# Edge-attention graph layer with node update and four-hop diffusion over sorted edges

A Trainium2 kernel in raw Bass, and a series of changes to it. Each change is traced through the code, then its result is given.

The first block sorts edge codes, builds row tables and prepares weights; the second runs 49 steps of 512 edges, gathering node rows, computing attention and scatter-adding sums into `agg`. The third block walks `NCH + 1` = 66 node chunks to fill `x1`, and then the vector engine builds the edge weights `wt` and the reciprocal normalisers `inv`. Four hops follow, each with `NB` = 49 trips of `B` = 8 columns: gather rows, multiply by `wt`, run a running sum along columns, scale by `inv`, and store to `u[h]`, a total, or both. A matmul with `chain` carries sums across partitions, and a last block forms the normalised output. Engines run their own instruction streams, and explicit semaphore counts order the hand-overs of SBUF, PSUM and DRAM data within a block.

## The inputs

The reference program's inputs, by name, type and shape:

~~~text
x: float32 [50000, 128]
src: int32 [25000]
dst: int32 [25000]
edge_attr3_4x1: float32 [25000, 4, 1]
edge_attr_70: float32 [25000, 70]
L0_gnn_Wf: float32 [449, 128]
L0_gnn_bf: float32 [128]
L0_gnn_Wq: float32 [128, 128]
L0_gnn_Wk: float32 [128, 128]
L0_gnn_Wa: float32 [128, 1]
L0_gnn_Wu: float32 [128, 128]
L0_gnn_bu: float32 [128]
~~~

## The kernel

This version passes the check below. Parts that the changes do not touch are left out, as marked.

~~~python
from contextlib import ExitStack
import concourse.bass as bass
from concourse import mybir
F32 = mybir.dt.float32
F16 = mybir.dt.float16
I32 = mybir.dt.int32
ALU = mybir.AluOpType
ACT = mybir.ActivationFunctionType
N = 50000
E = 25000
D = 128
H = 4
HF = D // H
EF = 65
Q = 4
ST = Q * 128
NS = -(-E // ST)
NT = NS * Q
NP = NT * 128
HALF = NT // 2
TAIL = E - (NT - 1) * 128
ZP, ZR = 96, 11
ROWS = NS * ZP * ZR
assert ROWS >= N + ST
AW = D + 4
XW = D + 1
EPS = 1e-5
C = 392
M = 128 * C
XROW = M
ZROW = M + 128
UR = ZROW + 8
B = 8
NB = C // B
SN = 512
SHIFT = 15
BIAS = 256
EP, EC = 125, 200
PAD_CODE = (N + BIAS) << SHIFT
PAD = 2.0 ** ((PAD_CODE >> 23) - 127) * (1 + (PAD_CODE & 0x7FFFFF) / 2.0 ** 23)
HI = 98
HG = 4
NHG = 2 * EC // HG
R = 6
NCH = (N // 128) // R
NMAIN = NCH * R * 128
NREST = N - NMAIN
FLIPS = {k: 2 if k == 9 else 1 for k in range(1, 17)}
def sort_before(k):
    return 1 + sum(FLIPS[i] + 2 * i + (2 if i >= 10 else 0) for i in range(1, k))
def build(nc, x, src, dst, e_in, ea_in, Wf, bf, Wq, Wk, Wa, Wu, bu, out):
    key_rows = nc.dram_tensor("key_rows", (NP,), I32).ap()
    agg = nc.dram_tensor("agg", (ROWS, AW), F32).ap()
    x1 = nc.dram_tensor("x1", (N, XW), F32).ap()
    edge_d = nc.dram_tensor("edge_d", (E, 8), F32).ap()
    sorted_d = nc.dram_tensor("sorted_d", (128 * SN,), F32).ap()
    row_of = nc.dram_tensor("row_of", (HI * 512,), I32).ap()
    u = [nc.dram_tensor(f"u{i}", (UR, D), F32).ap() for i in range(3)]
    total = [nc.dram_tensor(f"total{i}", (UR, D), F32).ap() for i in range(3)]
    with ExitStack() as ctx:
        def sb(name, shape, dt=F32, stage=None):
            return (stage or ctx).enter_context(nc.sbuf_tensor(name, shape, dt))
        def sem(name):
            return ctx.enter_context(nc.semaphore(name))
        bank = [ctx.enter_context(nc.psum_tensor(f"bank{i}", [128, 512], F32)) for i in range(8)]
        ident = sb("ident", [128, 128])
        pos = sb("pos", [128, ST])
        part = sb("part", [128, Q])
        after = sb("after", [128, 128])
        ones = sb("ones", [128, ST])
        first_row = sb("first_row", [128, 128])
        eps_t = sb("eps_t", [128, 1])
        key = sb("key", [128, 2 * NT])
        node_idx = sb("node_idx", [128, 2 * NT], I32)
        spare = sb("spare", [128, Q])
        before = sb("before", [128, Q, ST])
        attr = [sb(f"attr{i}", [128, Q, EF + 1]) for i in range(3)]
        za = [sb(f"za{i}", [128, Q, AW]) for i in range(2)]
        junk = sb("junk", [128, Q, ST])
        keyf = sb("keyf", [128, C])
        edge_id = sb("edge_id", [128, C], I32)
        cont = sb("cont", [128, C])
        in_first = sb("in_first", [128, C])
        is_end = sb("is_end", [128, C])
        first_idx = sb("first_idx", [128, 1], I32)
        chain = sb("chain", [128, 128])
        far_i = sb("far_i", [128, C], I32)
        far_row = sb("far_row", [128, C], I32)
        wt = sb("wt", [128, C, H])
        inv = sb("inv", [128, C, H])
        inv_first = sb("inv_first", [128, H])
        cross_sum = sb("cross_sum", [128, D])
        fin_idx = sb("fin_idx", [128, NCH * R], I32)
        fin_rest = sb("fin_rest", [NREST, 1], I32)
        w_attr = sb("w_attr", [EF + 1, D])
        w_src = sb("w_src", [128, 2, D])
        w_dst = sb("w_dst", [128, D])
        wu = sb("wu", [128, D])
        bu4 = sb("bu4", [128, 4, D])
        held = ctx.enter_context(ExitStack())
        pos_i = sb("pos_i", [128, ST], I32, held)
        part_i = sb("part_i", [128, Q], I32, held)
# ... lines 103 to 145 left out
        def sorted_rows(at):
            return sorted_d[at:at + M].rearrange("(p c) -> p c", c=C)
        with nc.Block() as block:
            @block.gpsimd
            def _(g):
                g.iota(id_i[:, :, :], [[0, 2], [1, EC]], base=0, channel_multiplier=EC).then_inc(iota_done, 1)
                g.iota(pos_i[:, :], [[1, ST]], base=0, channel_multiplier=0).then_inc(iota_done, 1)
                g.iota(part_i[:, :], [[128, Q]], base=0, channel_multiplier=1).then_inc(iota_done, 1)
                for d in range(2):
                    g.iota(rows_i[:, d, 1, :], [[1, 128]], base=N + (Q - 1) * 128,
                           channel_multiplier=0).then_inc(pads_set, 1)
            @block.sync
            def _(sp):
# ... lines 159 to 177 left out
                for i in range(4):
                    sp.dma_start(bu4[:, i, :], bu.rearrange("(o n) -> o n", o=1).to_broadcast([128, D])
                                 ).then_inc(w_in, 16)
                sp.wait_ge(edge_zero, 1)
# ... lines 182 to 186 left out
                                 rows_i[:, 0, h, :]).then_inc(key_rows_out, 16)
                sp.wait_ge(e_in_sem, 16)
                sp.wait_ge(edge_set, 1)
                sp.dma_start(edge_d.rearrange("(p c) w -> p (c w)", c=EC),
                             edge_t[:, :, :].rearrange("p c w -> p (c w)")).then_inc(edge_out, 16)
                sp.wait_ge(srt_set, sort_before(17))
                sp.dma_start(sorted_d[0:128 * SN].rearrange("(p c) -> p c", c=SN), srt[0][:, :]
                             ).then_inc(srt_out, 16)
                sp.wait_ge(srt_out, 16)
                sp.dma_start(code[:, :], sorted_rows(0).bitcast(I32)).then_inc(code_in, 16)
                sp.wait_ge(row_set, 1)
                sp.dma_start(row_of.rearrange("(p c) -> p c", c=512), row_i[:, :]).then_inc(row_out, 16)
                sp.wait_ge(row_out, 16)
                sp.dma_start(fin_idx[:, :], row_of[0:NMAIN].rearrange("(p k) -> p k", p=128)).then_inc(row_out, 16)
                sp.dma_start(fin_rest[:, :], row_of[NMAIN:N].rearrange("(p o) -> p o", o=1)).then_inc(row_out, 16)
                sp.wait_ge(row_out, 16 * 3)
                sp.wait_ge(edge_out, 16)
                sp.wait_ge(key_rows_out, 32)
                sp.wait_ge(code_in, 16)
            @block.scalar
            def _(act):
                act.wait_ge(zero_set, 1)
                for s in range(NS):
                    act.dma_start(agg[s * ZP * ZR:(s + 1) * ZP * ZR, :].rearrange("(p r) w -> p (r w)", p=ZP),
                                  zero[:, :]).then_inc(agg_zeroed, 16)
                for t in (*u, total[2]):
                    act.dma_start(t[ZROW:UR, :], zero[0:UR - ZROW, 0:D]).then_inc(agg_zeroed, 16)
                act.wait_ge(agg_zeroed, (NS + 4) * 16)
            @block.tensor
            def _(pe):
                pe.wait_ge(rows_f_set, 1)
                pe.wait_ge(const_set, 2)
                for i in range(4):
                    t = pe.transpose(bank[0][:, i * HALF:(i + 1) * HALF], rows_f[:, i, :], ident[0:HALF, 0:HALF])
                t.then_inc(key_t_done, 1)
                pe.wait_ge(w_in, 176)
                pe.transpose(bank[1][:, 0:128], wqk[:, 0, :], ident[:, :])
                pe.transpose(bank[1][:, 128:256], wqk[:, 1, :], ident[:, :]).then_inc(w_t, 1)
                pe.wait_ge(w_tc, 2)
                pe.matmul(bank[2][:, 0:128], wqk_t[:, 0, :], wqk_t[:, 1, :], start=True, stop=True).then_inc(w_m, 1)
                def turn(of, to, n):
                    pe.wait_ge(srt_set, n)
                    for i in range(4):
                        c = slice(i * 128, (i + 1) * 128)
                        t = pe.transpose(to[:, c], of[:, c], ident[:, :])
                    t.then_inc(srt_turned, 1)
                for k in range(10, 17):
                    a = sum(i + (2 if i >= 10 else 0) for i in range(1, k)) % 2
                    turn(srt[a], bank[3], sort_before(k) + FLIPS[k])
                    turn(srt[(a + 1 + k - 9) % 2], bank[4], sort_before(k) + FLIPS[k] + 1 + 2 * (k - 9))
                for n in range(NHG):
                    pe.wait_ge(hot_set, n + 1)
                    for i in range(HG):
                        t = pe.matmul(bank[5][0:HI, :], hot_hi[n % 2][:, i, :], hot_lo[n % 2][:, i, :],
                                      start=(n == 0 and i == 0), stop=(n == NHG - 1 and i == HG - 1))
                    t.then_inc(counted, 1)
                pe.wait_ge(cnt_set, 2)
                pe.matmul(bank[6][0:HI, 0:1], after[0:HI, 0:HI], row_sum[:, :], start=True, stop=True
                          ).then_inc(base_done, 1)
                pe.wait_ge(dec_set, 3)
                pe.transpose(bank[7][:, 0:128], key0[:, :], ident[:, :]).then_inc(key0_done, 1)
            @block.vector
            def _(v):
# ... lines 250 to 297 left out
                v.wait_ge(key_t_done, 1)
                v.tensor_copy(key[:, :], bank[0][:, 0:2 * NT]).then_inc(key_set, 1)
                v.wait_ge(w_in, 176)
                v.tensor_tensor(w_src[:, 0, :], w_raw[:, 0, :], w_raw[:, 2, :], ALU.add).then_inc(w_set, 1)
                v.tensor_tensor(w_dst[:, :], w_raw[:, 1, :], w_raw[:, 2, :], ALU.subtract).then_inc(w_set, 1)
                v.wait_ge(w_t, 1)
                v.tensor_copy(wqk_t[:, 0, :], bank[1][:, 0:128]).then_inc(w_tc, 1)
                v.tensor_scalar(wqk_t[:, 1, :], bank[1][:, 128:256], wa[:, 0:1], float(D) ** -0.5,
                                ALU.mult, ALU.mult).then_inc(w_tc, 1)
# ... lines 307 to 309 left out
                v.wait_ge(w_m, 1)
                v.tensor_copy(w_src[:, 1, :], bank[2][:, 0:128]).then_inc(w_set, 1)
                n, turned, a = 1, 0, 0
                def compare(a, s, n):
# ... lines 314 to 319 left out
                for k in range(1, 17):
# ... lines 321 to 338 left out
                    if k >= 10:
                        turned += 1
                        v.wait_ge(srt_turned, turned)
                        a = 1 - a
                        v.tensor_copy(srt[a][:, :], bank[3][:, :]).then_inc(srt_set, 1)
                        n += 1
                        for j in range(k - 1, 8, -1):
# ... lines 346 to 349 left out
                        a = 1 - a
                        v.tensor_copy(srt[a][:, :], bank[4][:, :]).then_inc(srt_set, 1)
                        n += 1
                    for j in range(min(k - 1, 8), -1, -1):
# ... lines 354 to 366 left out
                v.wait_ge(counted, NHG)
                v.tensor_copy(cnt[:, :], bank[5][0:HI, :]).then_inc(cnt_set, 1)
                v.wait_ge(cnt_set, 1)
                v.tensor_reduce(row_sum[:, :], cnt[:, :], mybir.AxisListType.X, ALU.add).then_inc(cnt_set, 1)
                v.wait_ge(base_done, 1)
                v.tensor_copy(base_sb[:, :], bank[6][0:HI, 0:1]).then_inc(cnt_set, 1)
                v.wait_ge(cnt_set, 3)
                v.tensor_tensor_scan(cum[:, :], ones[0:HI, :], cnt[:, :], base_sb[:, 0:1], ALU.mult, ALU.add
# ... lines 375 to 405 left out
                v.wait_ge(cnt_set, 19)
                v.tensor_tensor(row_i[:, :], span_f[:, 0, :], span_r[:, 1, :], ALU.add).then_inc(row_set, 1)
                v.wait_ge(code_in, 16)
                v.tensor_scalar(edge_id[:, :], code[:, :], (1 << SHIFT) - 1, None, ALU.bitwise_and).then_inc(dec_set, 1)
# ... lines 410 to 459 left out
        with nc.Block() as block:
            @block.sync
            def _(sp):
                for s in range(NS):
                    t, par = s % 3, s % 2
                    if s >= 3:
                        sp.wait_ge(turned, s - 2)
                        sp.wait_ge(mask_set, s - 2)
                    if s == NS - 1:
                        sp.dma_start(attr[t][:, 0:Q - 1, 0:EF],
                                     ea_in[s * ST:s * ST + (Q - 1) * 128, 0:EF]
                                     .rearrange("(j p) f -> p j f", p=128)).then_inc(attr_in[t], 16)
                        sp.dma_start(attr[t][:, Q - 1, 0:EF], ea_in[0:128, 0:EF]).then_inc(attr_in[t], 16)
                        sp.wait_ge(attr_in[t], s // 3 * 16 + 32)
                        sp.dma_start(attr[t][0:TAIL, Q - 1, 0:EF], ea_in[E - TAIL:E, 0:EF]).then_inc(attr_in[t], 16)
                    else:
                        sp.dma_start(attr[t][:, :, 0:EF], ea_in[s * ST:(s + 1) * ST, 0:EF]
                                     .rearrange("(j p) f -> p j f", p=128)).then_inc(attr_in[t], 16)
                    if s >= 2:
                        sp.wait_ge(same_set, s - 1)
                        sp.wait_ge(n_earlier, s - 1)
                    sp.dma_start(key_row[par][:, :], key_rows[s * ST:(s + 1) * ST]
                                 .rearrange("(o n) -> o n", o=1).to_broadcast([128, ST])).then_inc(row_in[par], 16)
            @block.gpsimd
            def _(g):
                def scatter(s):
                    g.wait_ge(sc_done, s + 1)
                    g.wait_ge(r_copied, s + 1)
                    if s >= 1:
                        g.wait_ge(scat[(s - 1) % 2], ((s - 1) // 2 + 1) * 64)
                    for j in range(Q):
                        g.indirect_dma_start(agg[:, :], bass.IndirectOffsetOnAxis(
                            ap=sc_idx[:, s * Q + j:s * Q + j + 1], axis=0),
                            summed[s % 2][:, j, :], None, compute_op=ALU.add).then_inc(scat[s % 2], 16)
                for s in range(NS):
                    if s >= 3:
                        g.wait_ge(turned, s - 2)
                    for j in range(Q):
                        g.indirect_dma_start(xs[s % 3][:, j, :], None, x[:, :], bass.IndirectOffsetOnAxis(
                            ap=node_idx[:, s * Q + j:s * Q + j + 1], axis=0)).then_inc(x_in[s % 3], 16)
                    for j in range(Q):
                        c = NT + s * Q + j
                        g.indirect_dma_start(xd[s % 3][:, j, :], None, x[:, :], bass.IndirectOffsetOnAxis(
                            ap=node_idx[:, c:c + 1], axis=0)).then_inc(x_in[s % 3], 16)
                    if s >= 2:
                        scatter(s - 2)
                for s in (NS - 2, NS - 1):
                    scatter(s)
                for i in range(2):
                    g.wait_ge(scat[i], (NS + 1 - i) // 2 * 64)
            @block.tensor
            def _(pe):
# ... lines 512 to 522 left out
                for s in range(NS):
                    i = s % 3
                    pe.wait_ge(x_in[i], (s // 3 + 1) * 128)
                    pe.wait_ge(attr_in[i], s // 3 * 16 + (48 if s == NS - 1 else 16))
                    for j in range(Q):
                        c = slice(j * 128, (j + 1) * 128)
# ... lines 529 to 546 left out
            def _(act):
                def copy_sums(s):
                    act.wait_ge(r_done, s + 1)
                    if s >= 2:
                        act.wait_ge(scat[s % 2], s // 2 * 64)
                    act.copy(summed[s % 2][:, 0:2, :], r_bank[0][:, 0:2 * AW].rearrange("p (j w) -> p j w", j=2)
                             ).then_inc(half_copied, 1)
                    act.wait_ge(half_copied, s + 1)
                    act.copy(summed[s % 2][:, 2:4, :], r_bank[1][:, 0:2 * AW].rearrange("p (j w) -> p j w", j=2)
                             ).then_inc(r_copied, 1)
                for s in range(NS):
                    act.wait_ge(turned, s + 1)
                    if s >= 1:
                        act.wait_ge(mm_done, s)
                    act.copy(xs_t[:, :], t_src[:, :]).then_inc(turned_sb, 1)
                    act.copy(xd_t[:, :], t_dst[:, :]).then_inc(turned_sb, 1)
                    act.copy(attr_t[:, :], t_attr[0:EF + 1, :]).then_inc(turned_sb, 1)
                    act.wait_ge(neg_set, s + 1)
                    act.activation(ex[:, :], neg[:, :], ACT.Exp).then_inc(ex_set, 1)
                    if s >= 1:
                        copy_sums(s - 1)
                    act.wait_ge(logit_set, s * Q + Q)
                    act.activation(att[:, :], logit[:, :], ACT.Tanh).then_inc(att_set, 1)
                    act.wait_ge(att_set, s + 1)
                    act.activation(exp_att[:, :], att[:, :], ACT.Exp).then_inc(exp_set, 1)
                copy_sums(NS - 1)
            @block.vector
            def _(v):
                for s in range(NS):
                    i, par = s % 3, s % 2
                    tile = slice(s * Q, (s + 1) * Q)
                    v.wait_ge(attr_in[i], s // 3 * 16 + (48 if s == NS - 1 else 16))
                    v.tensor_scalar(mask[:, :], attr[i][:, :, 0], 8.0, None, ALU.is_lt).then_inc(mask_set, 1)
                    v.wait_ge(row_in[par], s // 2 * 16 + 16)
# ... lines 581 to 641 left out
        def shape(s):
            return (NREST, 1) if s == NCH else (128, R)
# ... lines 644 to 648 left out
        def norm_sems(tag):
            return (*(sem(tag + n) for n in ("res_set", "stat_set", "mv_set", "log_set", "rstd_set", "shift_set",
                                             "normed_set")), [sem(f"{tag}written{i}") for i in range(2)])
        def moments(v, s, sems):
            P, RR = shape(s)
# ... lines 654 to 662 left out
        def root(act, s, sems):
            P, RR = shape(s)
            res_set, stat_set, mv_set, log_set, rstd_set, shift_set, normed_set, written = sems
            act.wait_ge(mv_set, s + 1)
            act.activation(log_v[s % 2][0:P, 0:RR], mv[s % 4][0:P, 0:RR, 1], ACT.Ln, bias=eps_t[0:P, 0:1]
                           ).then_inc(log_set, 1)
            act.wait_ge(log_set, s + 1)
            act.activation(rstd[s % 4][0:P, 0:RR], log_v[s % 2][0:P, 0:RR], ACT.Exp, scale=-0.5).then_inc(rstd_set, 1)
        def shifts(v, s, sems):
            P, RR = shape(s)
# ... lines 673 to 676 left out
        def scale(act, s, sems, rows=None):
            P, RR = shape(s)
            res_set, stat_set, mv_set, log_set, rstd_set, shift_set, normed_set, written = sems
            act.wait_ge(shift_set, s + 1)
            if s >= 2:
                act.wait_ge(written[s % 2], s // 2 * 16)
            for r in range(RR):
                t = act.activation(normed[s % 2][0:P, r, 0:D], res[s % 4][0:P, r, :], ACT.Identity,
                                   bias=shift[s % 4][0:P, r:r + 1], scale=rstd[s % 4][0:P, r:r + 1])
            if rows is None:
                t.then_inc(normed_set, 1)
            else:
                at = fin_rest[:, :] if s == NCH else rows[:, s * R:s * R + R]
                act.copy(normed[s % 2][0:P, 0:RR, D].bitcast(I32), at).then_inc(normed_set, 1)
        def put(sp, s, sems, to, w=D):
            P, RR = shape(s)
# ... lines 693 to 695 left out
        def xcv(slot, P, RR, w):
            return xc[slot][0:P, 0:RR * w].rearrange("p (r f) -> p r f", r=RR)
# ... lines 698 to 704 left out
        def halves(s):
            return 1 if s == NCH else 2
        with nc.Block() as block:
            @block.sync
            def _(sp):
                for s in range(NCH + 1):
                    P, RR = shape(s)
                    if s >= 4:
                        sp.wait_ge(n_res, s - 3)
                    sp.dma_start(xcv(s % 4, P, RR, D), chunk(x, s, D)).then_inc(chunk_in[s % 4], 16)
                    sp.dma_start(ag[s % 4][0:P, 0:RR, :], chunk(agg, s, AW)).then_inc(chunk_in[s % 4], 16)
                    if s >= 4:
                        put(sp, s - 4, n_sems, x1, XW)
                for s in range(NCH - 3, NCH + 1):
                    put(sp, s, n_sems, x1, XW)
                for i in range(2):
                    sp.wait_ge(n_written[i], (NCH + 2 - i) // 2 * 16)
            @block.gpsimd
            def _(g):
                for c in range(C):
                    g.indirect_dma_start(edge_s[:, c, :], None, edge_d[:, :], bass.IndirectOffsetOnAxis(
                        ap=edge_id[:, c:c + 1], axis=0)).then_inc(edge_in, 16)
                g.wait_ge(edge_in, C * 16)
            @block.scalar
            def _(act):
                act.preload_act_table_set("natural_log_exp_and_others")
                for s in range(NCH + 4):
                    if s <= NCH:
                        P, RR = shape(s)
                        act.wait_ge(chunk_in[s % 4], s // 4 * 32 + 32)
                        act.activation(decay[0:P, s % 4, 0:RR], ag[s % 4][0:P, 0:RR, D], ACT.Exp, scale=-1.0
                                       ).then_inc(decay_set, 1)
                    if 2 <= s <= NCH + 2:
                        root(act, s - 2, n_sems)
                    if s >= 3:
                        scale(act, s - 3, n_sems, fin_idx)
                    if s <= NCH:
                        act.wait_ge(xa_turned, s + 1)
                        if s >= 1:
                            act.wait_ge(node_mm, s)
                        b = 4 * (s % 2)
                        for h in range(halves(s)):
                            c = min(RR - 4 * h, 4) * 128
                            act.copy(xa_t[:, h * 512:h * 512 + c], bank[b + h][:, 0:c]).then_inc(xa_t_set, 1)
            @block.tensor
            def _(pe):
                for s in range(NCH + 1):
                    P, RR = shape(s)
                    b = 4 * (s % 2)
                    pe.wait_ge(xa_set, s + 1)
                    for r in range(RR):
                        t = pe.transpose(bank[b + r // 4][:, r % 4 * 128:r % 4 * 128 + P], xa[0:P, r, :],
                                         ident[0:P, 0:P])
                    t.then_inc(xa_turned, 1)
                    if s >= 2:
                        pe.wait_ge(n_res, s - 1)
                    for h in range(halves(s)):
                        c = min(RR - 4 * h, 4)
                        pe.matmul(bank[b + 2 + h][0:P, 0:c * 128], first_row[:, 0:P],
                                  bu4[:, 0:c, :].rearrange("p r f -> p (r f)"), start=True, stop=False)
                    pe.wait_ge(xa_t_set, s * 2 + halves(s))
                    for r in range(RR):
                        o = bank[b + 2 + r // 4][0:P, r % 4 * 128:r % 4 * 128 + 128]
                        t = pe.matmul(o, xa_t[:, r * 128:r * 128 + P], wu[:, :], start=False,
                                      stop=(r % 4 == 3 or r == RR - 1))
                    t.then_inc(node_mm, 1)
                pe.wait_ge(wt_set, 10)
                pe.matmul(bank[0][:, 0:H], chain[:, :], e_last[:, :], start=True, stop=True).then_inc(last_done, 1)
            @block.vector
            def _(v):
                def make_xa(s):
                    P, RR = shape(s)
                    v.wait_ge(decay_set, s + 1)
                    if s >= 1:
                        v.wait_ge(xa_turned, s)
                    for r in range(RR):
                        t = v.scalar_tensor_tensor(xa[0:P, r, :], ag[s % 4][0:P, r, 0:D],
                                                   decay[0:P, s % 4, r:r + 1], xcv(s % 4, P, RR, D)[:, r, :],
                                                   ALU.mult, ALU.add)
                    t.then_inc(xa_set, 1)
                def make_res(s):
                    P, RR = shape(s)
# ... lines 787 to 790 left out
                    for h in range(halves(s)):
                        c = min(RR - 4 * h, 4)
                        t = v.tensor_tensor(res[s % 4][0:P, 4 * h:4 * h + c, :],
                                            xcv(s % 4, P, RR, D)[:, 4 * h:4 * h + c, :],
                                            bank[b + 2 + h][0:P, 0:c * 128].rearrange("p (r f) -> p r f", f=128),
                                            ALU.add)
                    t.then_inc(n_res, 1)
                    moments(v, s, n_sems)
                for s in range(NCH + 3):
                    if s <= NCH:
                        make_xa(s)
                    if s >= 2:
                        shifts(v, s - 2, n_sems)
                    if 1 <= s <= NCH + 1:
                        make_res(s - 1)
                v.wait_ge(edge_in, C * 16)
                v.tensor_tensor(far[:, :], edge_s[:, :, 0], keyf[:, :], ALU.subtract).then_inc(wt_set, 1)
                for h in range(H):
                    v.tensor_tensor_scan(e_sum[:, h, :], cont[:, :], edge_s[:, :, 1 + h], 0.0, ALU.mult, ALU.add
                                         ).then_inc(wt_set, 1)
                v.wait_ge(wt_set, 5)
                for h in range(H):
                    v.tensor_copy(e_last[:, h:h + 1], e_sum[:, h, C - 1:C]).then_inc(wt_set, 1)
                v.tensor_tensor(differ[:, :], far[:, :], keyf[:, :], ALU.not_equal).then_inc(wt_set, 1)
                v.tensor_scalar(far_i[:, :], far[:, :], 0.0, None, ALU.max).then_inc(wt_set, 1)
                v.wait_ge(wt_set, 11)
                v.tensor_tensor(wt[:, :, :], edge_s[:, :, 1:1 + H], differ[:, :].unsqueeze(2).to_broadcast([128, C, H]),
                                ALU.mult).then_inc(wt_set, 1)
                v.wait_ge(last_done, 1)
                v.tensor_copy(e_carry[:, :], bank[0][:, 0:H]).then_inc(wt_set, 1)
                v.wait_ge(wt_set, 13)
                for h in range(H):
                    v.scalar_tensor_tensor(e_sum[:, h, :], in_first[:, :], e_carry[:, h:h + 1], e_sum[:, h, :],
                                           ALU.mult, ALU.add).then_inc(wt_set, 1)
                v.wait_ge(wt_set, 17)
                v.scalar_tensor_tensor(inv[:, :, :].rearrange("p c h -> p h c"), e_sum[:, :, :], 0.0, e_sum[:, :, :],
                                       ALU.is_equal, ALU.add).then_inc(wt_set, 1)
                v.wait_ge(wt_set, 18)
                v.reciprocal(inv[:, :, :], inv[:, :, :]).then_inc(wt_set, 1)
                v.wait_ge(wt_set, 19)
                for h in range(H):
                    v.tensor_tensor_reduce(junk[:, h, 0:C], inv[:, :, h], is_end[:, :], 1.0, 0.0, ALU.mult, ALU.add,
                                           inv_first[:, h:h + 1]).then_inc(wt_set, 1)
                v.wait_ge(wt_set, 23)
        held.close()
        gx = [sb(f"gx{i}", [128, B * XW], F32, held) for i in range(4)]
        zt = [sb(f"zt{i}", [128, B, D], F32, held) for i in range(2)]
        us = [sb(f"us{i}", [128, B, D], F32, held) for i in range(3)]
        tp = [sb(f"tp{i}", [128, B, D], F32, held) for i in range(3)]
        tn = [sb(f"tn{i}", [128, B, D], F32, held) for i in range(3)]
        first_u = sb("first_u", [128, D], F32, held)
        cross = sb("cross", [128, D], F32, held)
        g_in = [sem(f"h_g_in{i}") for i in range(4)]
        t_in = [sem(f"h_t_in{i}") for i in range(3)]
        u_out = [sem(f"h_u_out{i}") for i in range(3)]
        t_out = [sem(f"h_t_out{i}") for i in range(3)]
        (z_set, run_set, us_set, tn_set, row_kept, first_in, carried, x_set, x_out) = (sem("h_" + n) for n in (
            "z_set", "run_set", "us_set", "tn_set", "row_kept", "first_in", "carried", "x_set", "x_out"))
        def hop(h):
            source = x1 if h == 0 else u[h - 1]
            idx = far_i if h == 0 else far_row
            width = XW if h == 0 else D
            share = (1.0, 0.5, 1.0 / 6, 1.0 / 24)[h]
            so_far = (None, u[0], total[0], total[1])[h]
            target = total[h - 1] if h else None
            done = h * NB
            run0, x0 = h * C, h * 3
            t0 = (h - 1) * NB
            def slot(b, m, n):
                return n * ((NB - 1 - b % m) // m + 1) + b // m
            def rows(t, b):
                return t[0:M, :].rearrange("(p c) f -> p c f", c=C)[:, b * B:(b + 1) * B, :]
            def outs(i, n):
                return slot(i, 3, n + 1) * 16
            def by_head(t):
                return t[:, :, :].rearrange("p j (h f) -> p (j h) f", h=H)
            def per_head(w, cs):
                return w[:, cs, :].rearrange("p j h -> p (j h)").unsqueeze(2).to_broadcast([128, B * H, HF])
            def gxv(i):
                return gx[i][:, 0:B * width].rearrange("p (j f) -> p j f", j=B)
            with nc.Block() as block:
                @block.sync
                def _(sp):
                    for b in range(NB + 1):
                        if h and b < NB:
                            if b >= 3:
                                sp.wait_ge(tn_set, t0 + b - 2)
                            sp.dma_start(tp[b % 3][:, :, :], rows(so_far, b)).then_inc(t_in[b % 3], 16)
                        if b >= 1:
                            k = b - 1
                            if h < 3:
                                sp.wait_ge(us_set, done + k + 1)
                                sp.dma_start(rows(u[h], k), us[k % 3][:, :, :]).then_inc(u_out[k % 3], 16)
                            if h:
                                sp.wait_ge(tn_set, t0 + k + 1)
                                sp.dma_start(rows(target, k), tn[k % 3][:, :, :]).then_inc(t_out[k % 3], 16)
                    sp.wait_ge(x_set, x0 + 3)
                    if h < 3:
                        sp.dma_start(u[h][XROW:XROW + 128, :], cross[:, :]).then_inc(x_out, 16)
                        for i in range(3):
                            sp.wait_ge(u_out[i], outs(i, h))
                    else:
                        sp.dma_start(target[XROW:XROW + 128, :], cross[:, :]).then_inc(x_out, 16)
                    if h:
                        for i in range(3):
                            sp.wait_ge(t_out[i], outs(i, h - 1))
                    sp.wait_ge(x_out, h * 16 + 16)
                @block.gpsimd
                def _(g):
                    for b in range(NB):
                        if b >= 4:
                            g.wait_ge(z_set, done + b - 3)
                            if h == 0:
                                g.wait_ge(row_kept, b - 3)
                        for j in range(B):
                            c = b * B + j
                            g.indirect_dma_start(gx[b % 4][:, j * width:(j + 1) * width], None, source[:, :],
                                                 bass.IndirectOffsetOnAxis(ap=idx[:, c:c + 1], axis=0)
                                                 ).then_inc(g_in[b % 4], 16)
                    for i in range(3):
                        if h < 3:
                            g.wait_ge(u_out[i], outs(i, h))
                        else:
                            g.wait_ge(t_out[i], outs(i, 2))
                    table = u[h] if h < 3 else target
                    g.indirect_dma_start(first_u[:, :], None, table[0:M, :],
                                         bass.IndirectOffsetOnAxis(ap=first_idx[:, 0:1], axis=0)
                                         ).then_inc(first_in, 16)
                    g.wait_ge(first_in, h * 16 + 16)
                @block.tensor
                def _(pe):
                    pe.wait_ge(run_set, run0 + C - 1)
                    pe.matmul(bank[0][:, 0:D], chain[:, :], zt[(NB - 1) % 2][:, B - 1, :], start=True, stop=True
                              ).then_inc(carried, 1)
                @block.scalar
                def _(act):
                    if h == 0:
                        for b in range(NB):
                            act.wait_ge(g_in[b % 4], (slot(b, 4, h) + 1) * B * 16)
                            act.copy(far_row[:, b * B:(b + 1) * B], gxv(b % 4)[:, :, D].bitcast(I32)
                                     ).then_inc(row_kept, 1)
                @block.vector
                def _(v):
                    for b in range(NB):
                        cs = slice(b * B, (b + 1) * B)
                        z = zt[b % 2]
                        v.wait_ge(g_in[b % 4], (slot(b, 4, h) + 1) * B * 16)
                        if h == 0:
                            for i in range(H):
                                f = slice(i * HF, (i + 1) * HF)
                                t = v.scalar_tensor_tensor(z[:, :, f], gxv(b % 4)[:, :, f], 1.0,
                                                           wt[:, cs, i].unsqueeze(2).to_broadcast([128, B, HF]),
                                                           ALU.mult, ALU.mult)
                            t.then_inc(z_set, 1)
                        else:
                            v.scalar_tensor_tensor(by_head(z), by_head(gxv(b % 4)), 1.0, per_head(wt, cs),
                                                   ALU.mult, ALU.mult).then_inc(z_set, 1)
                        v.wait_ge(z_set, done + b + 1)
                        for j in range(B):
                            c = b * B + j
                            if c == 0:
                                continue
                            prev = z[:, j - 1, :] if j else zt[1 - b % 2][:, B - 1, :]
                            if c >= 2:
                                v.wait_ge(run_set, run0 + c - 1)
                            v.scalar_tensor_tensor(z[:, j, :], prev, cont[:, c:c + 1], z[:, j, :], ALU.mult, ALU.add
                                                   ).then_inc(run_set, 1)
                        v.wait_ge(run_set, run0 + b * B + B - 1)
                        if h < 3 and b >= 3:
                            v.wait_ge(u_out[b % 3], slot(b, 3, h) * 16)
                        v.scalar_tensor_tensor(by_head(us[b % 3]), by_head(z), 1.0, per_head(inv, cs),
                                               ALU.mult, ALU.mult).then_inc(us_set, 1)
                        if h:
                            v.wait_ge(t_in[b % 3], slot(b, 3, h - 1) * 16 + 16)
                            if b >= 3:
                                v.wait_ge(t_out[b % 3], slot(b, 3, h - 1) * 16)
                            v.wait_ge(us_set, done + b + 1)
                            v.scalar_tensor_tensor(tn[b % 3][:, :, :], us[b % 3][:, :, :], share, tp[b % 3][:, :, :],
                                                   ALU.mult, ALU.add).then_inc(tn_set, 1)
                    v.wait_ge(carried, h + 1)
                    v.tensor_tensor(cross[:, :].rearrange("p (h f) -> p h f", h=H),
                                    bank[0][:, 0:D].rearrange("p (h f) -> p h f", h=H),
                                    inv_first[:, :].unsqueeze(2).to_broadcast([128, H, HF]), ALU.mult
                                    ).then_inc(x_set, 1)
                    v.wait_ge(x_set, x0 + 1)
                    v.scalar_tensor_tensor(cross_sum[:, :], cross[:, :], share, cross_sum[:, :], ALU.mult, ALU.add
                                           ).then_inc(run_set, 1)
                    v.wait_ge(first_in, h * 16 + 16)
                    v.wait_ge(run_set, run0 + C)
                    if h < 3:
                        v.tensor_tensor(cross[:, :], cross[:, :], first_u[:, :], ALU.add).then_inc(x_set, 2)
                    else:
                        v.tensor_tensor(cross[:, :], cross_sum[:, :], first_u[:, :], ALU.add).then_inc(x_set, 2)
        for h in range(4):
            hop(h)
        held.close()
        xc = [sb(f"o_xc{i}", [128, R * XW], F32, held) for i in range(4)]
        ag = [sb(f"o_ag{i}", [128, R, AW], F32, held) for i in range(4)]
        res = [sb(f"o_res{i}", [128, R, D], F32, held) for i in range(4)]
# ... lines 990 to 999 left out
        with nc.Block() as block:
            @block.sync
            def _(sp):
                for s in range(NCH + 1):
                    P, RR = shape(s)
                    if s >= 4:
                        sp.wait_ge(o_res, s - 3)
                    sp.dma_start(xcv(s % 4, P, RR, XW), chunk(x1, s, XW)).then_inc(o_in[s % 4], 16)
                    if s >= 4:
                        put(sp, s - 4, o_sems, out)
                for s in range(NCH - 3, NCH + 1):
                    put(sp, s, o_sems, out)
                for i in range(2):
                    sp.wait_ge(o_written[i], (NCH + 2 - i) // 2 * 16)
            @block.gpsimd
            def _(g):
                for s in range(NCH + 1):
                    P, RR = shape(s)
                    if s >= 4:
                        g.wait_ge(o_res, s - 3)
                    for r in range(RR):
                        at = fin_rest[:, :] if s == NCH else fin_idx[:, s * R + r:s * R + r + 1]
                        g.indirect_dma_start(ag[s % 4][0:P, r, 0:D], None, total[2][:, :],
                                             bass.IndirectOffsetOnAxis(ap=at, axis=0)).then_inc(o_row[s % 4], 16)
            @block.scalar
            def _(act):
                for s in range(NCH + 2):
                    if s <= NCH:
                        root(act, s, o_sems)
                    if s >= 1:
                        scale(act, s - 1, o_sems)
            @block.vector
            def _(v):
                for s in range(NCH + 2):
                    if s <= NCH:
                        P, RR = shape(s)
                        v.wait_ge(o_in[s % 4], s // 4 * 16 + 16)
                        v.wait_ge(o_row[s % 4], (s // 4 * R + RR) * 16)
                        if s >= 4:
                            v.wait_ge(o_normed, s - 3)
                        v.scalar_tensor_tensor(res[s % 4][0:P, 0:RR, :], xcv(s % 4, P, RR, XW)[:, :, 0:D], 2.0,
                                               ag[s % 4][0:P, 0:RR, 0:D], ALU.mult, ALU.add).then_inc(o_res, 1)
                        moments(v, s, o_sems)
                    if s >= 1:
                        shifts(v, s - 1, o_sems)
_INS = ['x', 'src', 'dst', 'edge_attr3_4x1', 'edge_attr_70', 'L0_gnn_Wf', 'L0_gnn_bf', 'L0_gnn_Wq', 'L0_gnn_Wk',
        'L0_gnn_Wa', 'L0_gnn_Wu', 'L0_gnn_bu']
def kernel(**inputs):
# ... lines 1048 to 1053 left out
    for name in _INS:
        a = _np.ascontiguousarray(inputs[name])
        arrays[f"in_{name}_dram"] = a
        args.append(nc.dram_tensor(f"in_{name}_dram", a.shape, _mybir.dt.from_np(a.dtype), kind="ExternalInput").ap())
    args.append(nc.dram_tensor("out_0_dram", (N, D), _mybir.dt.float32, kind="ExternalOutput").ap())
# ... lines 1059 to 1062 left out
~~~

## The check

Each version is built for the chip and then run in the instruction-level simulator with its race detector on. The run must end, and the outputs must be finite and agree with the reference within bounds. A version can fail by a data race (a PSUM bank conflict among them), a semaphore race, a deadlock, NaN or inf, wrong values, a read of memory that it has not written, or a refusal by the build. The simulator fills memory that was never written with NaN and refuses most reads of bytes that still belong to an earlier tile.

## Change 1, to the kernel above

~~~diff
--- before.py
+++ after.py
@@ -196,10 +196,15 @@
                 sp.dma_start(code[:, :], sorted_rows(0).bitcast(I32)).then_inc(code_in, 16)
                 sp.wait_ge(row_set, 1)
                 sp.dma_start(row_of.rearrange("(p c) -> p c", c=512), row_i[:, :]).then_inc(row_out, 16)
-                sp.wait_ge(row_out, 16)
+                with nc.allow_non_contiguous_dma(reason="one word a row"):
+                    sp.dma_start(x1[0:97 * 512, D:XW].rearrange("(p c) o -> p (c o)", c=512),
+                                 row_i[0:97, :].bitcast(F32)).then_inc(row_out, 16)
+                    sp.dma_start(x1[97 * 512:N, D:XW].rearrange("(p c) o -> p (c o)", p=1),
+                                 row_i[97:98, 0:N - 97 * 512].bitcast(F32)).then_inc(row_out, 16)
+                sp.wait_ge(row_out, 16 * 3)
                 sp.dma_start(fin_idx[:, :], row_of[0:NMAIN].rearrange("(p k) -> p k", p=128)).then_inc(row_out, 16)
                 sp.dma_start(fin_rest[:, :], row_of[NMAIN:N].rearrange("(p o) -> p o", o=1)).then_inc(row_out, 16)
-                sp.wait_ge(row_out, 16 * 3)
+                sp.wait_ge(row_out, 16 * 5)
                 sp.wait_ge(edge_out, 16)
                 sp.wait_ge(key_rows_out, 32)
                 sp.wait_ge(code_in, 16)
~~~

The sync queue now also writes `row_i` into column `D` of `x1` with two one-word-per-row stores, and the `row_out` waits are raised to match. Two things are to be checked: whether the 97-partition store's access patterns and descriptor count per engine are within what a DMA accepts, and whether each `row_out` threshold covers every transfer whose data is used next.

The large store names 97 partitions of `row_i` and 97 groups of 512 rows of `x1`. The slowest dimension is 97 on both sides, a prime, so one engine carries the transfer. Each word of `x1[0:97 * 512, D:XW]` is its own run: 97 * 512 = 49664 descriptors, and one for the semaphore. The Trainium skill's page "DMA: Bandwidth & Descriptors" allows 65535 per engine. The second store moves 50000 - 49664 = 336 words over 16 engines, 21 each. Both take their partitions from dim 0, both sides are `F32`, and the one-word runs of `x1` are issued under `nc.allow_non_contiguous_dma`, so the patterns are accepted.

Three transfers are in flight on `row_out` when `sp.wait_ge(row_out, 16 * 3)` runs: `row_of` and the two stores. 48 is everything issued, so `row_of` has landed before `fin_idx` and `fin_rest` read it. Those two loads bring the total to 80, which `16 * 5` asks for in full. Reads of `row_i` and writes of `x1` are thus over before the block ends, and the node stage stores to `x1` only after it.

Verdict: it passes the check.

Result: the version passed the check.

## Change 2, to the kernel above

~~~diff
--- before.py
+++ after.py
@@ -62,7 +62,8 @@
             return (stage or ctx).enter_context(nc.sbuf_tensor(name, shape, dt))
         def sem(name):
             return ctx.enter_context(nc.semaphore(name))
-        bank = [ctx.enter_context(nc.psum_tensor(f"bank{i}", [128, 512], F32)) for i in range(8)]
+        psum = ctx.enter_context(nc.psum_tensor("psum", [128, 4096], F32))
+        bank = [psum[:, i * 512:(i + 1) * 512] for i in range(8)]
         ident = sb("ident", [128, 128])
         pos = sb("pos", [128, ST])
         part = sb("part", [128, Q])
@@ -86,8 +87,9 @@
         chain = sb("chain", [128, 128])
         far_i = sb("far_i", [128, C], I32)
         far_row = sb("far_row", [128, C], I32)
-        wt = sb("wt", [128, C, H])
-        inv = sb("inv", [128, C, H])
+        wt = psum[:, 0:C * H].rearrange("p (c h) -> p c h", h=H)
+        inv = psum[:, 2048:2048 + C * H].rearrange("p (c h) -> p c h", h=H)
+        carry = bank[7][:, 384:384 + D]
         inv_first = sb("inv_first", [128, H])
         cross_sum = sb("cross_sum", [128, D])
         fin_idx = sb("fin_idx", [128, NCH * R], I32)
@@ -769,7 +771,7 @@
                                       stop=(r % 4 == 3 or r == RR - 1))
                     t.then_inc(node_mm, 1)
                 pe.wait_ge(wt_set, 10)
-                pe.matmul(bank[0][:, 0:H], chain[:, :], e_last[:, :], start=True, stop=True).then_inc(last_done, 1)
+                pe.matmul(carry[:, 0:H], chain[:, :], e_last[:, :], start=True, stop=True).then_inc(last_done, 1)
             @block.vector
             def _(v):
                 def make_xa(s):
@@ -814,19 +816,20 @@
                 v.tensor_tensor(differ[:, :], far[:, :], keyf[:, :], ALU.not_equal).then_inc(wt_set, 1)
                 v.tensor_scalar(far_i[:, :], far[:, :], 0.0, None, ALU.max).then_inc(wt_set, 1)
                 v.wait_ge(wt_set, 11)
-                v.tensor_tensor(wt[:, :, :], edge_s[:, :, 1:1 + H], differ[:, :].unsqueeze(2).to_broadcast([128, C, H]),
+                v.wait_ge(n_res, NCH + 1)
+                v.tensor_tensor(wt, edge_s[:, :, 1:1 + H], differ[:, :].unsqueeze(2).to_broadcast([128, C, H]),
                                 ALU.mult).then_inc(wt_set, 1)
                 v.wait_ge(last_done, 1)
-                v.tensor_copy(e_carry[:, :], bank[0][:, 0:H]).then_inc(wt_set, 1)
+                v.tensor_copy(e_carry[:, :], carry[:, 0:H]).then_inc(wt_set, 1)
                 v.wait_ge(wt_set, 13)
                 for h in range(H):
                     v.scalar_tensor_tensor(e_sum[:, h, :], in_first[:, :], e_carry[:, h:h + 1], e_sum[:, h, :],
                                            ALU.mult, ALU.add).then_inc(wt_set, 1)
                 v.wait_ge(wt_set, 17)
-                v.scalar_tensor_tensor(inv[:, :, :].rearrange("p c h -> p h c"), e_sum[:, :, :], 0.0, e_sum[:, :, :],
+                v.scalar_tensor_tensor(e_sum[:, :, :], e_sum[:, :, :], 0.0, e_sum[:, :, :],
                                        ALU.is_equal, ALU.add).then_inc(wt_set, 1)
                 v.wait_ge(wt_set, 18)
-                v.reciprocal(inv[:, :, :], inv[:, :, :]).then_inc(wt_set, 1)
+                v.reciprocal(inv.rearrange("p c h -> p h c"), e_sum[:, :, :]).then_inc(wt_set, 1)
                 v.wait_ge(wt_set, 19)
                 for h in range(H):
                     v.tensor_tensor_reduce(junk[:, h, 0:C], inv[:, :, h], is_end[:, :], 1.0, 0.0, ALU.mult, ALU.add,
@@ -920,7 +923,7 @@
                 @block.tensor
                 def _(pe):
                     pe.wait_ge(run_set, run0 + C - 1)
-                    pe.matmul(bank[0][:, 0:D], chain[:, :], zt[(NB - 1) % 2][:, B - 1, :], start=True, stop=True
+                    pe.matmul(carry, chain[:, :], zt[(NB - 1) % 2][:, B - 1, :], start=True, stop=True
                               ).then_inc(carried, 1)
                 @block.scalar
                 def _(act):
@@ -969,7 +972,7 @@
                                                    ALU.mult, ALU.add).then_inc(tn_set, 1)
                     v.wait_ge(carried, h + 1)
                     v.tensor_tensor(cross[:, :].rearrange("p (h f) -> p h f", h=H),
-                                    bank[0][:, 0:D].rearrange("p (h f) -> p h f", h=H),
+                                    carry.rearrange("p (h f) -> p h f", h=H),
                                     inv_first[:, :].unsqueeze(2).to_broadcast([128, H, HF]), ALU.mult
                                     ).then_inc(x_set, 1)
                     v.wait_ge(x_set, x0 + 1)
~~~

PSUM becomes one tensor holding `wt`, `inv` and a `carry` region in `bank[7]`, and both chain matmuls write `carry`. Two things are to be checked: whether the `carry` matmul in `hop` never accesses `bank[7]` while the vector engine reads `inv` there for `us`, and whether `wt` is written only after all node-stage accesses to `bank[0]` through `bank[3]` have finished.

`inv` starts at column 2048 and holds 392 * 4 = 1568 words, up to column 3615. Bank 7 starts at 3584, so the last 32 words, edge columns 384 to 391, lie in it; trip b = 48 reads them through `per_head(inv, cs)`. `carry` is words 384 to 511 of that bank. In hop 0 `pe.wait_ge(run_set, run0 + C - 1)` asks for 391. The vector engine's `v.wait_ge(run_set, run0 + b * B + B - 1)` asks for 384 + 7 = 391 before its `us` product. One increment, from c = 391, releases both, and `v.wait_ge(carried, h + 1)` comes only after the product.

So a PE write and a vector read use bank 7 on all 128 partitions with nothing between them. The Trainium skill's page "PSUM — Partial Sum Buffer" makes this a collision even on disjoint words.

At the second place, `v.wait_ge(n_res, NCH + 1)` precedes the `wt` write and asks for 66, one from each trip's last addition out of its banks. The scalar copies precede those trips' matmuls through `xa_t_set`. The unordered pair in bank 7 remains.

Verdict: it fails with a data race.

Result: the version failed with a data race.

~~~text
PsumBankConflict: PSUM bank conflict (core 0): DVE READ(psum) and the earlier PE WRITE(psum) both use PSUM bank 7, partitions 0-31, and nothing orders them: the earlier instruction is PE instruction #3536 and engine DVE is only synchronized with PE instructions through #3535. Two engines may not access one 2048-byte PSUM bank within the same 32-partition quadrant at the same time, reads included and whether or not their bytes overlap (here partitions 0-127 on PE and 0-127 on DVE): the bank is one single-ported RAM per partition and the hardware does not arbitrate. On trn2 the NEFF runs to completion and NRT reports TRAINIUM_NC_ERROR_TYPE_PSUM_COLLISION (NRT_EXEC_COMPLETED_WITH_ERR, code 1004), a colliding read can return corrupted data and a colliding Activation or DVE write is mostly dropped; measured for every pairing of a PE write, an Activation read or write and a DVE read or write in one block, clean across quadrants and across banks. Order the two with a semaphore wait, or put them on different banks. (neuron-cc's scheduler fences such pairs, in a pass concourse does not run; Tile serializes the accesses to each PSUM bank.)
[cut]
~~~

## Change 3, to the kernel above

~~~diff
--- before.py
+++ after.py
@@ -62,7 +62,8 @@
             return (stage or ctx).enter_context(nc.sbuf_tensor(name, shape, dt))
         def sem(name):
             return ctx.enter_context(nc.semaphore(name))
-        bank = [ctx.enter_context(nc.psum_tensor(f"bank{i}", [128, 512], F32)) for i in range(8)]
+        psum = ctx.enter_context(nc.psum_tensor("psum", [128, 4096], F32))
+        bank = [psum[:, i * 512:(i + 1) * 512] for i in range(8)]
         ident = sb("ident", [128, 128])
         pos = sb("pos", [128, ST])
         part = sb("part", [128, Q])
@@ -86,8 +87,9 @@
         chain = sb("chain", [128, 128])
         far_i = sb("far_i", [128, C], I32)
         far_row = sb("far_row", [128, C], I32)
-        wt = sb("wt", [128, C, H])
-        inv = sb("inv", [128, C, H])
+        wt = psum[:, 0:C * H].rearrange("p (c h) -> p c h", h=H)
+        inv = psum[:, 2048:2048 + C * H].rearrange("p (c h) -> p c h", h=H)
+        carry = bank[3][:, 384:384 + D]
         inv_first = sb("inv_first", [128, H])
         cross_sum = sb("cross_sum", [128, D])
         fin_idx = sb("fin_idx", [128, NCH * R], I32)
@@ -737,7 +739,7 @@
                     if 2 <= s <= NCH + 2:
                         root(act, s - 2, n_sems)
                     if s >= 3:
-                        scale(act, s - 3, n_sems, fin_idx)
+                        scale(act, s - 3, n_sems)
                     if s <= NCH:
                         act.wait_ge(xa_turned, s + 1)
                         if s >= 1:
@@ -823,10 +825,10 @@
                     v.scalar_tensor_tensor(e_sum[:, h, :], in_first[:, :], e_carry[:, h:h + 1], e_sum[:, h, :],
                                            ALU.mult, ALU.add).then_inc(wt_set, 1)
                 v.wait_ge(wt_set, 17)
-                v.scalar_tensor_tensor(inv[:, :, :].rearrange("p c h -> p h c"), e_sum[:, :, :], 0.0, e_sum[:, :, :],
+                v.scalar_tensor_tensor(e_sum[:, :, :], e_sum[:, :, :], 0.0, e_sum[:, :, :],
                                        ALU.is_equal, ALU.add).then_inc(wt_set, 1)
                 v.wait_ge(wt_set, 18)
-                v.reciprocal(inv[:, :, :], inv[:, :, :]).then_inc(wt_set, 1)
+                v.reciprocal(inv.rearrange("p c h -> p h c"), e_sum[:, :, :]).then_inc(wt_set, 1)
                 v.wait_ge(wt_set, 19)
                 for h in range(H):
                     v.tensor_tensor_reduce(junk[:, h, 0:C], inv[:, :, h], is_end[:, :], 1.0, 0.0, ALU.mult, ALU.add,
@@ -920,7 +922,7 @@
                 @block.tensor
                 def _(pe):
                     pe.wait_ge(run_set, run0 + C - 1)
-                    pe.matmul(bank[0][:, 0:D], chain[:, :], zt[(NB - 1) % 2][:, B - 1, :], start=True, stop=True
+                    pe.matmul(carry, chain[:, :], zt[(NB - 1) % 2][:, B - 1, :], start=True, stop=True
                               ).then_inc(carried, 1)
                 @block.scalar
                 def _(act):
@@ -969,7 +971,7 @@
                                                    ALU.mult, ALU.add).then_inc(tn_set, 1)
                     v.wait_ge(carried, h + 1)
                     v.tensor_tensor(cross[:, :].rearrange("p (h f) -> p h f", h=H),
-                                    bank[0][:, 0:D].rearrange("p (h f) -> p h f", h=H),
+                                    carry.rearrange("p (h f) -> p h f", h=H),
                                     inv_first[:, :].unsqueeze(2).to_broadcast([128, H, HF]), ALU.mult
                                     ).then_inc(x_set, 1)
                     v.wait_ge(x_set, x0 + 1)
~~~

`wt`, `inv` and `carry` move into one PSUM tensor, and the node stage calls `scale` without `fin_idx`. Two things are to be checked: whether column `D` of `x1` still holds each node's row index when `hop` copies it into `far_row`, and whether the `last_done` matmul into `bank[0][:, 0:H]` and the `wt` write keep off each other's words.

In `scale`, the activations write `normed[s % 2][0:P, r, 0:D]`, words 0 to 127 of each row. Word `D` is written by `act.copy(normed[s % 2][0:P, 0:RR, D].bitcast(I32), at)`, under the `else` of `if rows is None:`. The call `scale(act, s - 3, n_sems)` leaves `rows` at `None`, so only `t.then_inc(normed_set, 1)` runs. The sync queue still calls `put(sp, s - 4, n_sems, x1, XW)`, with a width of 129. The first such store, of chunk 0 from `normed[0]`, reads word 128 of every row, which this tile has never written. It reads bytes that nothing in this stage has written. Hop 0 would then copy column `D` into `far_row`, which the later hops use as gather indices.

The second place is broken too. `wt` covers words 0 to 1567, and the matmul into `bank[0][:, 0:H]` covers words 0 to 3. It waits for `wt_set` 10 and the `wt` write for 11, and `last_done` is waited on only after that write. Both follow the node loop, whose stores begin at s = 4, so the unwritten read comes first.

Verdict: it reads memory that it has not written, or goes out of bounds.

Result: the version read memory that it had not written, or went out of bounds.

~~~text
RuntimeError: Attempt to read data for sbuf tensor normed0 (id: 124) accessed memory that's potentially conflicting with
  - row_i (line 62, 
~~~

## Change 4, to the kernel above

~~~diff
--- before.py
+++ after.py
@@ -62,7 +62,8 @@
             return (stage or ctx).enter_context(nc.sbuf_tensor(name, shape, dt))
         def sem(name):
             return ctx.enter_context(nc.semaphore(name))
-        bank = [ctx.enter_context(nc.psum_tensor(f"bank{i}", [128, 512], F32)) for i in range(8)]
+        psum = ctx.enter_context(nc.psum_tensor("psum", [128, 4096], F32))
+        bank = [psum[:, i * 512:(i + 1) * 512] for i in range(8)]
         ident = sb("ident", [128, 128])
         pos = sb("pos", [128, ST])
         part = sb("part", [128, Q])
@@ -86,8 +87,9 @@
         chain = sb("chain", [128, 128])
         far_i = sb("far_i", [128, C], I32)
         far_row = sb("far_row", [128, C], I32)
-        wt = sb("wt", [128, C, H])
-        inv = sb("inv", [128, C, H])
+        wt = psum[:, 0:C * H].rearrange("p (c h) -> p c h", h=H)
+        inv = psum[:, 2048:2048 + C * H].rearrange("p (c h) -> p c h", h=H)
+        carry = bank[3][:, 384:384 + D]
         inv_first = sb("inv_first", [128, H])
         cross_sum = sb("cross_sum", [128, D])
         fin_idx = sb("fin_idx", [128, NCH * R], I32)
@@ -769,7 +771,7 @@
                                       stop=(r % 4 == 3 or r == RR - 1))
                     t.then_inc(node_mm, 1)
                 pe.wait_ge(wt_set, 10)
-                pe.matmul(bank[0][:, 0:H], chain[:, :], e_last[:, :], start=True, stop=True).then_inc(last_done, 1)
+                pe.matmul(bank[7][:, 0:H], chain[:, :], e_last[:, :], start=True, stop=True).then_inc(last_done, 1)
             @block.vector
             def _(v):
                 def make_xa(s):
@@ -814,19 +816,20 @@
                 v.tensor_tensor(differ[:, :], far[:, :], keyf[:, :], ALU.not_equal).then_inc(wt_set, 1)
                 v.tensor_scalar(far_i[:, :], far[:, :], 0.0, None, ALU.max).then_inc(wt_set, 1)
                 v.wait_ge(wt_set, 11)
-                v.tensor_tensor(wt[:, :, :], edge_s[:, :, 1:1 + H], differ[:, :].unsqueeze(2).to_broadcast([128, C, H]),
+                v.wait_ge(n_res, NCH + 1)
+                v.tensor_tensor(wt, edge_s[:, :, 1:1 + H], differ[:, :].unsqueeze(2).to_broadcast([128, C, H]),
                                 ALU.mult).then_inc(wt_set, 1)
                 v.wait_ge(last_done, 1)
-                v.tensor_copy(e_carry[:, :], bank[0][:, 0:H]).then_inc(wt_set, 1)
+                v.tensor_copy(e_carry[:, :], bank[7][:, 0:H]).then_inc(wt_set, 1)
                 v.wait_ge(wt_set, 13)
                 for h in range(H):
                     v.scalar_tensor_tensor(e_sum[:, h, :], in_first[:, :], e_carry[:, h:h + 1], e_sum[:, h, :],
                                            ALU.mult, ALU.add).then_inc(wt_set, 1)
                 v.wait_ge(wt_set, 17)
-                v.scalar_tensor_tensor(inv[:, :, :].rearrange("p c h -> p h c"), e_sum[:, :, :], 0.0, e_sum[:, :, :],
+                v.scalar_tensor_tensor(e_sum[:, :, :], e_sum[:, :, :], 0.0, e_sum[:, :, :],
                                        ALU.is_equal, ALU.add).then_inc(wt_set, 1)
                 v.wait_ge(wt_set, 18)
-                v.reciprocal(inv[:, :, :], inv[:, :, :]).then_inc(wt_set, 1)
+                v.reciprocal(inv.rearrange("p c h -> p h c"), e_sum[:, :, :]).then_inc(wt_set, 1)
                 v.wait_ge(wt_set, 19)
                 for h in range(H):
                     v.tensor_tensor_reduce(junk[:, h, 0:C], inv[:, :, h], is_end[:, :], 1.0, 0.0, ALU.mult, ALU.add,
@@ -920,7 +923,7 @@
                 @block.tensor
                 def _(pe):
                     pe.wait_ge(run_set, run0 + C - 1)
-                    pe.matmul(bank[0][:, 0:D], chain[:, :], zt[(NB - 1) % 2][:, B - 1, :], start=True, stop=True
+                    pe.matmul(carry, chain[:, :], zt[(NB - 1) % 2][:, B - 1, :], start=True, stop=True
                               ).then_inc(carried, 1)
                 @block.scalar
                 def _(act):
@@ -969,7 +972,7 @@
                                                    ALU.mult, ALU.add).then_inc(tn_set, 1)
                     v.wait_ge(carried, h + 1)
                     v.tensor_tensor(cross[:, :].rearrange("p (h f) -> p h f", h=H),
-                                    bank[0][:, 0:D].rearrange("p (h f) -> p h f", h=H),
+                                    carry.rearrange("p (h f) -> p h f", h=H),
                                     inv_first[:, :].unsqueeze(2).to_broadcast([128, H, HF]), ALU.mult
                                     ).then_inc(x_set, 1)
                     v.wait_ge(x_set, x0 + 1)
~~~

`wt` and `inv` move into one PSUM tensor, the `last_done` matmul targets `bank[7]`, and the `hop` matmul targets `carry` in `bank[3]`. Two things are to be checked: whether `e_carry` is copied from `bank[7][:, 0:H]` before `inv` is written there, and whether all reads of `wt` in `bank[3]` finish before each `carry` matmul starts.

`inv` ends with 32 words in bank 7, words 0 to 31, and the `last_done` matmul writes words 0 to 3 there. The vector engine waits for `last_done`, copies `e_carry` and raises `wt_set` to 13. `v.wait_ge(wt_set, 13)` precedes the four additions, which raise it to 17. The in-place `e_sum` step follows at 18, and `v.wait_ge(wt_set, 18)` stands before the `v.reciprocal` that writes `inv`. The copy is therefore complete first, and the tensor engine's last node-stage matmul has finished. The `wt` write stands behind `v.wait_ge(n_res, NCH + 1)`, the last addition of all 66 trips, so the node stage is done with banks 0 to 3.

`wt` has its last 32 words in bank 3, for columns 384 to 391, which only trip b = 48 reads. That product raises `z_set` to `done` + 49, which the vector engine awaits before the trip's running sums. The `carry` matmul waits for `run_set` >= `run0` + 391, given by c = 391 of that trip, so every read of `wt` in this hop is over. The concurrent `us` product reads `inv` in bank 7, another bank. The next hop's reads follow `v.wait_ge(carried, h + 1)`.

Verdict: it passes the check.

Result: the version passed the check.
